# A change to a kernel

A Trainium2 kernel in raw Bass. Each change is traced through the code before it is run; then its result is given, and at the end why.

## The inputs

From the reference program:

~~~python
kernel_name = 'mk_recurrent_d1_jaxref_r4_177763'
_drawn_inputs = setup_inputs
def setup_inputs(seed: int=0):
    np.random.seed(seed)
    _w = jnp.asarray
    def _L0_attn_setup():
        import jax, jax.numpy as jnp
        import numpy as np
        D_INNER = 512
        D_STATE = 16
        DT_RANK = 128
        BATCH = 2
        SEQLEN = 512
        key = jax.random.key(seed)
        ks = jax.random.split(key, 5)
        x = jax.random.normal(ks[0], (BATCH, SEQLEN, D_INNER), dtype=jnp.float32)
        x_proj_w = jax.random.normal(ks[1], (DT_RANK + 2 * D_STATE, D_INNER), dtype=jnp.float32) * (1.0 / np.sqrt(D_INNER))
        dt_proj_w = jax.random.normal(ks[2], (D_INNER, DT_RANK), dtype=jnp.float32) * (1.0 / np.sqrt(DT_RANK))
        dt_proj_b = jax.random.normal(ks[3], (D_INNER,), dtype=jnp.float32) * 0.1
        a_init = jnp.broadcast_to(jnp.arange(1, D_STATE + 1, dtype=jnp.float32)[None, :], (D_INNER, D_STATE))
        A_log = jnp.log(a_init)
        D_param = jnp.ones((D_INNER,), dtype=jnp.float32)
        return {'x': x, 'x_proj_w': x_proj_w, 'dt_proj_w': dt_proj_w, 'dt_proj_b': dt_proj_b, 'A_log': A_log, 'D_param': D_param}
    _L0_attn_in = _L0_attn_setup()
    def _L0_ffn_setup():
        import jax, jax.numpy as jnp
        import numpy as np
        N, S, D = (8, 512, 512)
        O = 512
        E = 8
        K = 2
        key = jax.random.key(seed)
        ks = jax.random.split(key, 5)
        scale_in = 1.0 / np.sqrt(D)
        x = jax.random.normal(ks[0], (N, S, D), dtype=jnp.float32)
        gate_w = jax.random.uniform(ks[1], (D, E), dtype=jnp.float32, minval=-scale_in, maxval=scale_in)
        gate_b = jax.random.uniform(ks[2], (E,), dtype=jnp.float32, minval=-scale_in, maxval=scale_in)
        expert_w = jax.random.uniform(ks[3], (E, D, O), dtype=jnp.float32, minval=-scale_in, maxval=scale_in)
        expert_b = jax.random.uniform(ks[4], (E, O), dtype=jnp.float32, minval=-scale_in, maxval=scale_in)
        return {'x': x, 'gate_w': gate_w, 'gate_b': gate_b, 'expert_w': expert_w, 'expert_b': expert_b}
    _L0_ffn_in = _L0_ffn_setup()
    _d = {'L0_attn_x': _L0_attn_in['x'], 'L0_attn_x_proj_w': _L0_attn_in['x_proj_w'], 'L0_attn_dt_proj_w': _L0_attn_in['dt_proj_w'], 'L0_attn_dt_proj_b': _L0_attn_in['dt_proj_b'], 'L0_attn_A_log': _L0_attn_in['A_log'], 'L0_attn_D_param': _L0_attn_in['D_param'], 'L0_ffn_gate_w': _L0_ffn_in['gate_w'], 'L0_ffn_gate_b': _L0_ffn_in['gate_b'], 'L0_ffn_expert_w': _L0_ffn_in['expert_w'], 'L0_ffn_expert_b': _L0_ffn_in['expert_b']}
    _x0 = _d['L0_attn_x']
    _d['L0_attn_x'] = jax.random.normal(jax.random.fold_in(jax.random.key(seed), 1), (16, 512, 512), dtype=_x0.dtype)
    del _x0
    return _d
def setup_inputs(seed=0):
    import zlib
    import numpy as np
    out = dict(_drawn_inputs(seed))
    spreads = {'L0_attn_D_param': (1.0, 0.2)}
    factors = {}
    for name, (base, spread) in spreads.items():
        noise = np.random.default_rng([zlib.crc32(name.encode()), seed]).standard_normal(out[name].shape)
        drawn = base * np.exp(spread * noise) if base else spread * noise
        out[name] = jnp.asarray(drawn.astype(out[name].dtype))
    for name, factor in factors.items():
        out[name] = (out[name] * factor).astype(out[name].dtype)
    return out
~~~

## The kernel

This version passes the check below. Parts that the changes do not touch are left out, as marked.

~~~python
from contextlib import ExitStack
import concourse.bass as bass
from concourse import mybir
ALU = mybir.AluOpType
ACT = mybir.ActivationFunctionType
AXIS = mybir.AxisListType
F32 = mybir.dt.float32
F32R = mybir.dt.float32r
U32 = mybir.dt.uint32
P = 128
LN_EPS = 1e-5
DA_BANKS = 3
D_SLOTS = 4
QUAD = 4
STEPS = {2: "Z1", 9: "Z2", 16: "NT0", 18: "NT1", 20: "NT2", 22: "NT3", 24: "NX0", 26: "NX1", 28: "Z3",
         35: "NK", 40: "NR", 41: "NS", 46: "NZ0"}
LEAD_STEPS = ["NT0", "NT1", "NT2", "NT3", "NX0", "NX1", "NR", "NS", "NZ0", "NK"]
ORDER = list(STEPS.values())
COPY_LAG = 6
DELTA_LAG = 10
DVE_LAG = 6
STATS_AT = 2
ROOT_AT = 8
NEWTON_AT = 8
APPLY_AT = 11
GATE_AT = 32
RANK_AT = 38
XD_AT = 11
XD_ADD_AT = 1
POOL_C = (1, 2, 1, 1, 1, 1, 1, 1, 2, 1, 1, 1, 1, 1, 2, 2)
TILES = 15
TILE_AT = {8 + (i * 36) // 10: i for i in range(TILES)}
TURN_LEAD = 4
EVAC_LAG = 1
RELU_LAG = 7
SIG_AT = (29, 31, 45, 47)
OUT_AT = (28, 31, 44, 47)
FIRST_AT = {3: (0, 1), 4: (2, 3)}
SECOND_AT = {5: (0, 1), 6: (2, 3)}
SCATTER_AT = {10: (0, 1), 11: (2, 3, 4), 12: (5, 6, 7)}
STORE_LAG = RELU_LAG + 1
ROWS_AT = (57, 60)
FIRST_ROWS_AT = (5, 6)
def build(nc, x, xw, dw, db, alog, dpar, gw, gb, ew, eb, out):
    B, T, D = x.shape
    R = dw.shape[0]
    N = alog.shape[2]
    E = gw.shape[1]
    DT, TT = D // P, T // P
    UNITS = DT * N
    NQ = N // QUAD
    QUADS = DT * NQ
    PROJ = R + 2 * N + E
    BLK = 2 * TT
    WRING = 3
    CONST = 5 + TILES + E
    CONST_P = CONST + E + 4
    ND = [QUAD - c for c in POOL_C]
    DVE_C = sum(ND)
    ctx = ExitStack()
    with ctx:
        def sb(name, shape, dt=F32):
            return ctx.enter_context(nc.sbuf_tensor(name, shape, dt))
        def psum(name, shape):
            return ctx.enter_context(nc.psum_tensor(name, shape, F32))
        def sem(name):
            return ctx.enter_context(nc.semaphore(name))
        bc_dram = nc.dram_tensor("bc_rows", (B, 2 * N * T), F32, kind="Internal").ap()
        xs_dram = [nc.dram_tensor(f"xs_rows{i}", (TILES * P, D), F32, kind="Internal").ap() for i in range(2)]
        ys_dram = [nc.dram_tensor(f"ys_rows{i}", (TILES * P, D), F32, kind="Internal").ap() for i in range(2)]
        scan_ps = psum("scan_ps", [P, DA_BANKS, T])
        y_ps = psum("y_ps", [P, 2, TT, P])
        xt_ps = psum("xt_ps", [P, DT, P])
        z_ps = psum("z_ps", [P, D])
        proj_ps = psum("proj_ps", [P, T])
        ident = sb("ident", [P, P])
# ... lines 77 to 88 left out
        gb_sb = sb("gb_sb", [P, E])
        eb_sb = sb("eb_sb", [P, D], F32R)
        w_sb = sb("w_sb", [P, WRING, DT, D])
        xn = sb("xn", [P, TT, D])
        stats = sb("stats", [P, TT, 6])
# ... lines 94 to 126 left out
        expert_u = sb("expert_u", [P, 2, TILES], U32)
        expert_hot = sb("expert_hot", [P, 2, TILES], F32R)
        row_f = sb("row_f", [P, BLK])
        row_u = sb("row_u", [P, 2, BLK], U32)
        xs = sb("xs", [P, 2, D])
        xsT = sb("xsT", [P, 2, DT, P])
        r_sb = sb("r_sb", [P, 2, D])
        acc = sb("acc", [P, TT, D])
# ... lines 135 to 137 left out
        x_in = sem("x_in")
        w_in = [sem(f"w_in{r}") for r in range(WRING)]
        b_in = [sem(f"b_in{q}") for q in range(NQ)]
        c_in = [sem(f"c_in{q}") for q in range(NQ)]
        xo_in = [sem("xo_in0"), sem("xo_in1")]
        xs_in = [sem("xs_in0"), sem("xs_in1")]
# ... lines 144 to 185 left out
        xst_ready = sem("xst_ready")
        z_done = sem("z_done")
        r_ready = sem("r_ready")
        sig_step = sem("sig_step")
        sig_ready = sem("sig_ready")
        out_step = sem("out_step")
        out_sum = sem("out_sum")
        def from_start(count):
            return max(count, 0) if isinstance(count, int) else count
        def is_last(b):
            return isinstance(b, int) and b == B - 1
        def is_first(b):
            return isinstance(b, int) and b == 0
        def step_no(b, name):
            if b is None:
                return LEAD_STEPS.index(name)
            order = [s for s in ORDER if s[0] != "N"] if is_last(b) else ORDER
            return b * len(ORDER) + (len(LEAD_STEPS) + order.index(name))
        def next_step(b, name):
            return step_no(None, name) if is_first(b) else step_no(b - 1, name)
        def delta_step(b, dt):
            return next_step(b, "NZ0") if dt == 0 else step_no(b, f"Z{dt}")
        def back(j, ring):
            return ring if j >= ring else j + UNITS - max(i for i in range(UNITS) if i % ring == j)
        def on_dve(j):
            return j % QUAD < ND[j // QUAD]
        def dve_no(b, j):
            return b * DVE_C + (sum(ND[:j // QUAD]) + j % QUAD)
        def quad_no(b, q):
            return b * QUADS + q
        def tile_no(b, i):
            return b * TILES + i
        def in_ring(pair, par, i):
            return pair * TILES + (par * TILES + i) // 2
        block = ctx.enter_context(nc.Block())
        def over_batches(eng, body):
            body(0, 0, 0)
            body(1, 1, 0)
            with eng.Fori(1, B // 2 - 1) as i:
                body(i * 2, 0, i)
                body(i * 2 + 1, 1, i)
            body(B - 2, 0, B // 2 - 1)
            body(B - 1, 1, B // 2 - 1)
        @block.sync
        def _(sp):
            def load_x(b):
                if b > 0:
                    sp.wait_ge(proj_done, next_step(b - 1, "NT3") + 1)
                    sp.wait_ge(sorted_st, b * BLK * 16)
                sp.dma_start(xn[:], x[b].rearrange("(t p) d -> p t d", p=P)).then_inc(x_in, 16)
            def zero_rows(i):
                for t in range(0, TILES, TT):
                    n = min(TT, TILES - t)
                    sp.dma_start(xs_dram[i][t * P:(t + n) * P, :].rearrange("(t p) d -> p t d", p=P),
                                 acc[:, 0:n, :]).then_inc(zero_st, 16)
            def send_bc(b):
                sp.wait_ge(proj_used, next_step(b, "NS") + 1)
                sp.dma_start(bc_dram[bass.ds(b, 1), :].rearrange("a (r t) -> (a r) t", t=T),
                             bc_row[:]).then_inc(bc_out, 16)
            def load_bc(b, q, which):
                dst, s, base = (b_sb, b_in, 0) if which == "b" else (c_sb, c_in, N * T)
                src = bc_dram[bass.ds(b, 1), base + q * QUAD * T:base + (q + 1) * QUAD * T]
                src = src.rearrange("a f -> (a f)").partition_broadcast(P)
                sp.dma_start(dst[:, q * QUAD:(q + 1) * QUAD, :].rearrange("p n t -> p (n t)"),
                             src).then_inc(s[q], 16)
            def next_b(b, q):
                sp.wait_ge(dbx_ready, quad_no(b, QUADS - NQ + q) + 1)
                load_bc(b + 1, q, "b")
            def next_c(b, q):
                sp.wait_ge(pp_ready, quad_no(b, QUADS - NQ + q) + 1)
                load_bc(b + 1, q, "c")
            def load_w(b, i):
                g = tile_no(b, i)
                sp.wait_ge(tiles_ready, b + 1)
                sp.wait_ge(z_done, from_start(g - WRING + 1))
                e = sp.value_load(expert_u[0:1, b % 2, i:i + 1], min_val=0, max_val=E - 1)
                sp.dma_start(w_sb[:, i % WRING], ew[bass.ds(e, 1)].rearrange("a (c k) o -> k (a c) o", k=P)
                             ).then_inc(w_in[i % WRING], 16)
            def load_xo(b, tt):
                sp.wait_ge(out_sum, from_start(b * TT + tt - 1))
                sp.dma_start(xo[:, tt % 2], x[b, tt * P:(tt + 1) * P, :]).then_inc(xo_in[tt % 2], 16)
            def store_out(b, tt):
                sp.wait_ge(out_sum, b * TT + tt + 1)
                sp.dma_start(out[b, tt * P:(tt + 1) * P, :], acc[:, tt]).then_inc(out_st[tt], 16)
            load_x(0)
            for dst, src in ((xwg_sb[:, :, 0:R + 2 * N], xw.rearrange("(c k) r -> k c r", k=P)), (dw_sb[:], dw),
                             (db_sb[:], db), (a_sb[:], alog), (dpar_sb[:], dpar),
                             (xwg_sb[:, :, R + 2 * N:], gw.rearrange("(c k) e -> k c e", k=P)),
                             (gb_sb[:], gb.rearrange("a e -> (a e)").partition_broadcast(P)),
                             (s_sb[0:E, 0, 0, :], eb), (s_sb[32:32 + E, 0, 0, :], eb)):
                sp.dma_start(dst, src).then_inc(w_const, 16)
            sp.wait_ge(acc_zero, 1)
            zero_rows(0)
            send_bc(0)
            sp.wait_ge(bc_out, 16)
            for q in range(NQ):
                load_bc(0, q, "b")
                load_bc(0, q, "c")
            zero_rows(1)
            load_w(0, 0)
            load_w(0, 1)
            load_x(1)
            for b in range(B):
                nxt = b < B - 1
                for i in range(TILES):
                    if i + 2 < TILES:
                        load_w(b, i + 2)
                    elif nxt:
                        load_w(b + 1, i + 2 - TILES)
                    if b > 0:
                        if i < NQ - 1:
                            next_c(b - 1, i + 1)
                        if i == 4:
                            load_xo(b - 1, 0)
                            load_xo(b - 1, 1)
                        if i == 9:
                            store_out(b - 1, 0)
                            load_xo(b - 1, 2)
                            store_out(b - 1, 1)
                            load_xo(b - 1, 3)
                        if i == 12:
                            store_out(b - 1, 2)
                    if nxt:
                        if i == 11:
                            send_bc(b + 1)
                        if i == 12:
                            sp.wait_ge(bc_out, (b + 2) * 16)
                            next_b(b, 0)
                        if i == 13:
                            next_b(b, 1)
                            if b > 0:
                                store_out(b - 1, 3)
                            if b < B - 2:
                                load_x(b + 2)
                        if i == 14:
                            next_b(b, 2)
                            next_b(b, 3)
                            next_c(b, 0)
            store_out(B - 2, 3)
            for tt in range(TT):
                load_xo(B - 1, tt)
                if tt >= 1:
                    store_out(B - 1, tt - 1)
            store_out(B - 1, TT - 1)
            for tt in range(TT):
                sp.wait_ge(out_st[tt], B * 16)
        @block.gpsimd
        def _(pool):
            nc.gpsimd.memset(ident[:], 0.0).then_inc(const_p, 1)
            nc.gpsimd.memset(pick_f[:], 0.0).then_inc(const_p, 1)
            nc.gpsimd.memset(tri[:], 1.0).then_inc(const_p, 1)
            nc.gpsimd.memset(ones[:], 1.0).then_inc(const_p, 1)
            nc.gpsimd.memset(seg[:], 1.0).then_inc(const_p, 1)
            for i in range(TILES):
                nc.gpsimd.memset(iota[:, i:i + 1], float(i)).then_inc(const_p, 1)
            for e in range(E):
                nc.gpsimd.memset(thr[:, e:e + 1], float(e * P)).then_inc(const_p, 1)
            pool.wait_ge(const_p, CONST)
            for e in range(E):
                nc.gpsimd.memset(seg[:, e * BLK:e * BLK + 1], 0.0).then_inc(const_p, 1)
            nc.gpsimd.affine_select(out=ident[:], in_=ident[:], compare_op=ALU.not_equal, fill=1.0,
                                    base=0, pattern=[[-1, P]], channel_multiplier=1).then_inc(const_p, 1)
            nc.gpsimd.affine_select(out=tri[:], in_=tri[:], compare_op=ALU.is_gt, fill=0.0,
                                    base=0, pattern=[[1, P]], channel_multiplier=-1).then_inc(const_p, 1)
            nc.gpsimd.affine_select(out=pick_f[:], in_=pick_f[:], compare_op=ALU.not_equal, fill=1.0,
                                    base=0, pattern=[[-1, E]], channel_multiplier=1).then_inc(const_p, 1)
            pool.wait_ge(const_p, CONST + E + 3)
            nc.gpsimd.affine_select(out=pick_f[:], in_=pick_f[:], compare_op=ALU.not_equal, fill=1.0,
                                    base=-32, pattern=[[-1, E]], channel_multiplier=1).then_inc(const_p, 1)
            def dbx_quad(b, j):
                dt, q = j // NQ, j % NQ
                if q == 0:
                    pool.wait_ge(u_ready, b * DT + dt + 1)
                if dt == 0:
                    pool.wait_ge(b_in[q], (b + 1) * 16)
                pool.wait_ge(scanned, from_start((quad_no(b, j) - 1) * QUAD))
                nc.gpsimd.tensor_tensor(dbx[:, j % 2], b_sb[:, q * QUAD:(q + 1) * QUAD, :],
                                        u_sb[:, dt % 2, :].unsqueeze(1).to_broadcast([P, QUAD, T]),
                                        ALU.mult).then_inc(dbx_ready, 1)
            def times_c_quad(b, q):
                no = quad_no(b, q)
                if q < NQ:
                    pool.wait_ge(c_in[q], (b + 1) * 16)
                pool.wait_ge(scanned, (no + 1) * QUAD)
                pool.wait_ge(p_ready, dve_no(b, q * QUAD + ND[q] - 1) + 1)
                pool.wait_ge(pp_used, from_start(no - 1))
                n = (q % NQ) * QUAD + ND[q]
                nc.gpsimd.tensor_tensor(pp_sb[:, q % 2, 0:POOL_C[q]], h_sb[:, q % 2, 0:POOL_C[q]],
                                        c_sb[:, n:n + POOL_C[q], :], ALU.mult).then_inc(pp_ready, 1)
            def scatter(b, par, blks):
                if 0 in blks:
                    pool.wait_ge(rows_ready, b + 1)
                    pool.wait_ge(xn_ready, (b + 1) * TT)
                    pool.wait_ge(xt_done, from_start((b - 1) * TILES))
                    pool.wait_ge(zero_st, 2 * 4 * 16)
                    nc.gpsimd.tensor_tensor(pool_pad[:, 0:1], ones[:, 0:1], ones[:, 0:1], ALU.mult)
                for blk in blks:
                    nc.gpsimd.indirect_dma_start(
                        xs_dram[par], bass.IndirectOffsetOnAxis(ap=row_u[:, par, blk:blk + 1], axis=0),
                        xn[:, blk % TT, :], None).then_inc(sorted_st, 16)
            def gather_first(b, par, pair, tts):
                if 0 in tts:
                    pool.wait_ge(ys_out[0], in_ring(pair, par, TILES + 1) * 16)
                    pool.wait_ge(ys_out[1], in_ring(pair, par, TILES) * 16)
                for tt in tts:
                    pool.wait_ge(out_st[tt], b * 16)
                nc.gpsimd.tensor_tensor(pool_pad[:, 1 + tts[0] // 2:2 + tts[0] // 2], ones[:, 0:1], ones[:, 0:1], ALU.mult)
                for tt in tts:
                    nc.gpsimd.indirect_dma_start(
                        acc[:, tt, :], None, ys_dram[par],
                        bass.IndirectOffsetOnAxis(ap=row_u[:, par, tt:tt + 1], axis=0)).then_inc(acc_in[tt], 16)
            def gather_second(b, par, tts):
                for tt in tts:
                    pool.wait_ge(acc_in[tt], b * 32 + 16)
                nc.gpsimd.tensor_tensor(pool_pad[:, 3 + tts[0] // 2:4 + tts[0] // 2], ones[:, 0:1], ones[:, 0:1], ALU.mult)
                for tt in tts:
                    nc.gpsimd.indirect_dma_start(
                        acc[:, tt, :], None, ys_dram[par],
                        bass.IndirectOffsetOnAxis(ap=row_u[:, par, TT + tt:TT + tt + 1], axis=0),
                        compute_op=ALU.add).then_inc(acc_in[tt], 16)
            def batch(b, par, pair):
                before = pair if par else pair - 1
                for j in range(QUADS):
                    dbx_quad(b, j)
                    if is_first(b) and j == 1:
                        scatter(0, 0, range(BLK))
# ... lines 412 to 428 left out
        def _(act):
            def ln_root(b):
                act.wait_ge(bn_done, b * 8 + 3)
                nc.scalar.activation(rstd[:], vpe[:], ACT.Ln).then_inc(ln_act, 1)
                act.wait_ge(ln_act, b * 2 + 1)
                nc.scalar.activation(rstd[:], rstd[:], ACT.Exp, scale=-0.5).then_inc(ln_act, 1)
            def ln_apply(b, tt):
                act.wait_ge(bn_done, (b + 1) * 8)
                nc.scalar.activation(xn[:, tt, :], xn[:, tt, :], ACT.Identity, scale=rstd[:, tt:tt + 1],
                                     bias=shift[:, tt:tt + 1]).then_inc(xn_ready, 1)
            def copy_t(b, par, dt, no):
                act.wait_ge(proj_done, no + 1)
                if dt == 0:
                    act.wait_ge(u_ready, from_start((b - 1) * DT))
                    act.wait_ge(xd_ready, from_start((b - 1) * DT))
                nc.scalar.activation(xT[:, par, dt, :], proj_ps[:], ACT.Copy).then_inc(proj_used, 1)
            def copy_tok(b, pair, no):
                act.wait_ge(proj_done, no + 1)
                act.wait_ge(hot_ready, b)
                nc.scalar.activation(tok[:, 2 * pair:2 * pair + 2, :],
                                     proj_ps[:, 0:2 * PROJ].rearrange("p (t r) -> p t r", r=PROJ),
                                     ACT.Copy).then_inc(proj_used, 1)
            def copy_dun(no):
                act.wait_ge(proj_done, no + 1)
                nc.scalar.activation(dun[:], proj_ps[:], ACT.Copy).then_inc(proj_used, 1)
            def copy_bc(b, no):
                act.wait_ge(proj_done, no + 1)
                act.wait_ge(bc_out, b * 16)
                nc.scalar.activation(bc_row[:], proj_ps[0:2 * N, :], ACT.Copy).then_inc(proj_used, 1)
            def softplus(b, dt, no):
                k = b * DT + dt
                act.wait_ge(proj_done, no + 1)
                act.wait_ge(dbx_ready, from_start((k - 1) * NQ))
                bias = db_sb[:, dt:dt + 1]
                exp_part = u_sb[:, dt % 2, :]
                nc.scalar.activation(exp_part, proj_ps[:], ACT.Abs, bias=bias).then_inc(sp_step, 1)
                nc.scalar.activation(proj_ps[:], proj_ps[:], ACT.Relu, bias=bias).then_inc(sp_max, 1)
                act.wait_ge(sp_step, k * 2 + 1)
                nc.scalar.activation(exp_part, exp_part, ACT.Exp, scale=-1.0).then_inc(sp_step, 1)
                act.wait_ge(sp_step, k * 2 + 2)
                nc.scalar.activation(exp_part, exp_part, ACT.Ln, bias=1.0).then_inc(sp_ready, 1)
            def keep_delta(b, dt):
                act.wait_ge(u_ready, b * DT + dt + 1)
                nc.scalar.activation(delta[:, dt % 2, :], proj_ps[:], ACT.Copy).then_inc(proj_used, 1)
            def times_d(b, par, dt):
                act.wait_ge(proj_used, next_step(b, f"NT{dt}") + 1)
                act.wait_ge(xd_used, b * DT + dt)
                nc.scalar.activation(xD[:], xT[:, par, dt, :], ACT.Copy,
                                     scale=dpar_sb[:, dt:dt + 1]).then_inc(xd_ready, 1)
# ... lines 478 to 490 left out
            def copy_y(b, par, dt):
                k = b * DT + dt
                act.wait_ge(p_used, dve_no(b, dt * N + N - QUAD + ND[dt * NQ + NQ - 1] - 1) + 1)
                act.wait_ge(pp_used, (k + 1) * NQ)
                act.wait_ge(out_sum, from_start((b - 1) * TT))
                nc.scalar.activation(s_sb[:, par, :, dt * P:(dt + 1) * P], y_ps[:, dt % 2],
                                     ACT.Copy).then_inc(y_used, 1)
            def keep_turned(b, par, i):
                g = tile_no(b, i)
                act.wait_ge(xt_done, g + 1)
                act.wait_ge(z_done, from_start(g - 1))
                nc.scalar.activation(xsT[:, (par * TILES + i) % 2], xt_ps[:], ACT.Copy).then_inc(xst_ready, 1)
            def tile_relu(b, par, pair, i):
                slot = (par * TILES + i) % 2
                act.wait_ge(z_done, tile_no(b, i) + 1)
                act.wait_ge(ys_out[slot], in_ring(pair, par, i) * 16)
                nc.scalar.activation(r_sb[:, slot], z_ps[:], ACT.Relu, scale=0.5).then_inc(r_ready, 1)
            def load_rows(b, par, i):
                slot = (par * TILES + i) % 2
                act.wait_ge(xt_done, from_start(tile_no(b, i) - 1))
                if i < 2:
                    act.wait_ge(sorted_st, (b + 1) * BLK * 16)
                nc.scalar.dma_start(xs[:, slot], xs_dram[par][i * P:(i + 1) * P, :]).then_inc(xs_in[slot], 16)
            def store_rows(b, par, i):
                slot = (par * TILES + i) % 2
                act.wait_ge(r_ready, tile_no(b, i) + 1)
                if i == 0:
                    for tt in range(TT):
                        act.wait_ge(acc_in[tt], from_start((b - 1) * 32))
                nc.scalar.dma_start(ys_dram[par][i * P:(i + 1) * P, :], r_sb[:, slot]).then_inc(ys_out[slot], 16)
            def sigmoid(b, tt, copied):
                act.wait_ge(y_used, copied)
                c = b * TT * 2 + tt * 2
                z = y_ps[:, tt // 2].rearrange("p t q -> p (t q)")
                act.wait_ge(acc_in[tt], (b + 1) * 32)
                act.wait_ge(out_sum, from_start(b * TT + tt))
                nc.scalar.activation(z, acc[:, tt], ACT.Exp, scale=-1.0).then_inc(sig_step, 1)
                act.wait_ge(sig_step, c + 1)
                nc.scalar.activation(z, z, ACT.Ln, bias=1.0).then_inc(sig_step, 1)
                act.wait_ge(sig_step, c + 2)
                nc.scalar.activation(z, z, ACT.Exp, scale=-1.0).then_inc(sig_ready, 1)
# ... lines 532 to 548 left out
            def batch(b, par, pair):
                nxt = not is_last(b)
                for j in range(UNITS):
# ... lines 552 to 578 left out
                    if j % N == XD_AT and j // N < DT - 1:
                        times_d(b, par, j // N + 1)
                    if j - EVAC_LAG in TILE_AT:
                        keep_turned(b, par, TILE_AT[j - EVAC_LAG])
                        if TILE_AT[j - EVAC_LAG] + 2 < TILES:
                            load_rows(b, par, TILE_AT[j - EVAC_LAG] + 2)
                    if j in FIRST_ROWS_AT and is_first(b):
                        load_rows(0, 0, FIRST_ROWS_AT.index(j))
                    if j in ROWS_AT and nxt:
                        load_rows(b + 1, 1 - par, ROWS_AT.index(j))
                    if j - RELU_LAG in TILE_AT:
                        tile_relu(b, par, pair, TILE_AT[j - RELU_LAG])
                    if j - RELU_LAG + UNITS in TILE_AT and not is_first(b):
                        tile_relu(b - 1, 1 - par, pair if par else pair - 1, TILE_AT[j - RELU_LAG + UNITS])
                    if j - STORE_LAG in TILE_AT:
                        store_rows(b, par, TILE_AT[j - STORE_LAG])
                    if j - STORE_LAG + UNITS in TILE_AT and not is_first(b):
                        store_rows(b - 1, 1 - par, TILE_AT[j - STORE_LAG + UNITS])
                    if j % N == 12:
                        if j >= N:
# ... lines 599 to 605 left out
            for j in range(STORE_LAG + 1):
                if j < RELU_LAG and j - RELU_LAG + UNITS in TILE_AT:
                    tile_relu(B - 1, 1, B // 2 - 1, TILE_AT[j - RELU_LAG + UNITS])
                if j < STORE_LAG and j - STORE_LAG + UNITS in TILE_AT:
                    store_rows(B - 1, 1, TILE_AT[j - STORE_LAG + UNITS])
            copy_y(B - 1, 1, DT - 1)
            for tt in range(TT):
                sigmoid(B - 1, tt, B * DT)
        @block.vector
        def _(dve):
            def ln_stats(b, tt):
                dve.wait_ge(x_in, (b + 1) * 16)
                nc.vector.bn_stats(stats[:, tt, :], xn[:, tt, :]).then_inc(bn_done if tt == TT - 1 else bn_part, 1)
            def ln_var(b):
                dve.wait_ge(bn_part, (b + 1) * (TT - 1))
                dve.wait_ge(bn_done, b * 8 + 1)
                nc.vector.memset(pad[:], 0.0)
                for tt in range(TT):
                    last = nc.vector.bn_aggr(mv[:, tt, :], stats[:, tt, :])
                last.then_inc(bn_done, 1)
                dve.wait_ge(bn_done, b * 8 + 2)
                nc.vector.tensor_scalar(vpe[:], mv[:, :, 1], LN_EPS, None, ALU.add).then_inc(bn_done, 1)
# ... lines 628 to 640 left out
            def delta_u(b, par, dt):
                k = b * DT + dt
                dve.wait_ge(sp_ready, k + 1)
                dve.wait_ge(sp_max, k + 1)
                nc.vector.tensor_tensor(proj_ps[:], proj_ps[:], u_sb[:, dt % 2, :], ALU.add).then_inc(d_sum, 1)
                dve.wait_ge(d_sum, k + 1)
                dve.wait_ge(proj_used, next_step(b, f"NT{dt}") + 1)
                nc.vector.tensor_tensor(u_sb[:, dt % 2, :], proj_ps[:], xT[:, par, dt, :],
                                        ALU.mult).then_inc(u_ready, 1)
            GATE_CHAIN = 5
            def gate(b):
                dve.wait_ge(proj_used, next_step(b, "NX1") + 1)
                c = b * GATE_CHAIN
                nc.vector.tensor_tensor(logit[:], tok[:, :, R + 2 * N:],
                                        gb_sb[:].unsqueeze(1).to_broadcast([P, TT, E]), ALU.add).then_inc(gate_step, 1)
                dve.wait_ge(gate_step, c + 1)
                nc.vector.memset(pad[:], 0.0)
# ... lines 658 to 667 left out
                dve.wait_ge(gate_step, c + 4)
                nc.vector.tensor_tensor(hot[:, :, 0:TT], iota[:, 0:E].unsqueeze(2).to_broadcast([P, E, TT]),
                                        topf[:, :, 0].unsqueeze(1).to_broadcast([P, E, TT]),
                                        ALU.is_equal).then_inc(gate_step, 1)
                nc.vector.tensor_tensor(hot[:, :, TT:BLK], iota[:, 0:E].unsqueeze(2).to_broadcast([P, E, TT]),
                                        topf[:, :, 1].unsqueeze(1).to_broadcast([P, E, TT]),
                                        ALU.is_equal).then_inc(hot_ready, 1)
            RANK_CHAIN = 9
            def rank(b, par):
# ... lines 677 to 683 left out
                dve.wait_ge(rank_step, c + 1)
                nc.vector.tensor_tensor(over[:], by_expert[:, :, BLK - 1].unsqueeze(2).to_broadcast([P, E, E]),
                                        thr[:].unsqueeze(1).to_broadcast([P, E, E]), ALU.is_gt).then_inc(rank_step, 1)
                dve.wait_ge(rank_step, c + 2)
                nc.vector.tensor_reduce(tiles_of[:], over[:], AXIS.X, ALU.add).then_inc(rank_step, 1)
# ... lines 689 to 692 left out
                nc.vector.tensor_tensor(tiles_from[:], tiles_to[:], tiles_of[:], ALU.subtract).then_inc(rank_step, 1)
                nc.vector.tensor_tensor(upto[:], tiles_to[:].unsqueeze(1).to_broadcast([P, TILES, E]),
                                        iota[:].unsqueeze(2).to_broadcast([P, TILES, E]), ALU.is_le
                                        ).then_inc(rank_step, 1)
                dve.wait_ge(rank_step, c + 5)
                nc.vector.scalar_tensor_tensor(place[:], tiles_from[:].unsqueeze(2).to_broadcast([P, E, BLK]),
                                               float(P), by_expert, ALU.mult, ALU.add).then_inc(rank_step, 1)
                dve.wait_ge(rank_step, c + 7)
# ... lines 701 to 709 left out
                nc.vector.tensor_copy(expert_u[:, par, :], expert_f[:]).then_inc(tiles_ready, 1)
                nc.vector.tensor_scalar(expert_hot[:, par, :], expert_f[:], pidx[:, 0:1], None,
                                        ALU.is_equal).then_inc(ehot_ready, 1)
                dve.wait_ge(place_hot, b + 1)
# ... lines 714 to 732 left out
            def times_c(b, j):
                dt, n = j // N, j % N
                u = b * UNITS + j
                dve.wait_ge(scanned, u + 1)
                if dt == 0 and n % QUAD == 0:
                    dve.wait_ge(c_in[n // QUAD], (b + 1) * 16)
                dve.wait_ge(p_used, from_start(dve_no(b, j) - D_SLOTS + 1))
                nc.vector.tensor_tensor(p_sb[:, dve_no(0, j) % D_SLOTS, :], scan_ps[:, j % DA_BANKS, :], c_sb[:, n, :],
                                        ALU.mult).then_inc(p_ready, 1)
            def combine(b, par, tt):
                c = b * TT * 2 + tt * 2
                z = y_ps[:, tt // 2].rearrange("p t q -> p (t q)")
                dve.wait_ge(sig_ready, b * TT + tt + 1)
                dve.wait_ge(acc_in[tt], (b + 1) * 32)
                nc.vector.tensor_tensor(z, z, acc[:, tt], ALU.mult).then_inc(out_step, 1)
                dve.wait_ge(y_used, (b + 1) * DT)
                dve.wait_ge(out_step, c + 1)
                nc.vector.tensor_tensor(z, z, s_sb[:, par, tt], ALU.mult).then_inc(out_step, 1)
                dve.wait_ge(out_step, c + 2)
                dve.wait_ge(xo_in[tt % 2], (b * 2 + tt // 2 + 1) * 16)
                nc.vector.tensor_tensor(acc[:, tt], z, xo[:, tt % 2], ALU.add).then_inc(out_sum, 1)
            nc.vector.memset(acc[:], 0.0).then_inc(acc_zero, 1)
            for tt in range(TT):
                ln_stats(0, tt)
            ln_var(0)
            ln_newton(0)
            dve.wait_ge(a_exp, 1)
            nc.vector.tensor_scalar(a_sb[:], a_sb[:], -1.0, None, ALU.mult).then_inc(a_ready, 1)
            dve.wait_ge(const_p, CONST_P)
            nc.vector.scalar_tensor_tensor(pick_f[:], iota[:, 0:E], 1.0, pick_f[:], ALU.add, ALU.mult).then_inc(eb_step, 1)
            nc.vector.memset(eb_sb[:].bitcast(F32), 0.0).then_inc(eb_step, 1)
            dve.wait_ge(eb_step, 2)
            dve.wait_ge(w_const, 9 * 16)
            nc.vector.tensor_reduce(pidx[:], pick_f[:], AXIS.X, ALU.add).then_inc(eb_step, 1)
            for lo in (0, 32):
                nc.vector.tensor_copy(eb_sb[lo:lo + E, :], s_sb[lo:lo + E, 0, 0, :]).then_inc(eb_step, 1)
            dve.wait_ge(eb_step, 5)
            nc.vector.tensor_scalar(pidx[:], pidx[:], -1.0, None, ALU.add).then_inc(eb_step, 1)
            nc.vector.tensor_tensor(eb_sb[32:32 + E, :], s_sb[32:32 + E, 0, 0, :], eb_sb[32:32 + E, :].bitcast(F32),
                                    ALU.subtract).then_inc(eb_step, 1)
            delta_u(0, 0, 0)
            gate(0)
            dve.wait_ge(eb_step, 7)
            rank(0, 0)
            def batch(b, par, pair):
                nxt = not is_last(b)
                for j in range(UNITS):
                    scan(b, j)
                    if nxt:
                        if j in (STATS_AT, STATS_AT + 1):
                            ln_stats(b + 1, 2 * (j - STATS_AT))
                            ln_stats(b + 1, 2 * (j - STATS_AT) + 1)
                        if j == STATS_AT + 2:
                            ln_var(b + 1)
                        if j == NEWTON_AT:
                            ln_newton(b + 1)
                        if j == GATE_AT:
                            gate(b + 1)
                        if j == RANK_AT:
                            rank(b + 1, 1 - par)
                    name = STEPS.get(j - DVE_LAG)
                    if name and name[0] == "Z":
                        delta_u(b, par, int(name[1]))
                    if name == "NZ0" and nxt:
                        delta_u(b + 1, 1 - par, 0)
                    if j in OUT_AT and not is_first(b):
                        combine(b - 1, 1 - par, OUT_AT.index(j))
                    if j >= 1 and on_dve(j - 1):
                        times_c(b, j - 1)
            over_batches(dve, batch)
            for tt in range(TT):
                combine(B - 1, 1, tt)
        @block.tensor
        def _(pe):
            def bank_free(no):
                pe.wait_ge(proj_used, no)
            def turn_x(b, dt, no):
                bank_free(no)
                if dt == 0:
                    pe.wait_ge(xn_ready, (b + 1) * TT)
                for tt in range(TT):
                    last = nc.tensor.matmul(proj_ps[:, tt * P:(tt + 1) * P], xn[:, tt, dt * P:(dt + 1) * P],
                                            ident[:], start=True, stop=True, is_transpose=True)
                last.then_inc(proj_done, 1)
            def x_proj_gate(par, half, no):
                bank_free(no)
                for tt in (2 * half, 2 * half + 1):
                    for c in range(DT):
                        last = nc.tensor.matmul(proj_ps[:, (tt % 2) * PROJ:(tt % 2 + 1) * PROJ],
                                                xT[:, par, c, tt * P:(tt + 1) * P], xwg_sb[:, c, :],
                                                start=(c == 0), stop=(c == DT - 1))
                last.then_inc(proj_done, 1)
            def turn_tok(lo, hi, no):
                bank_free(no)
                for tt in range(TT):
                    last = nc.tensor.matmul(proj_ps[0:hi - lo, tt * P:(tt + 1) * P], tok[:, tt, lo:hi],
                                            ident[:], start=True, stop=True, is_transpose=True)
                last.then_inc(proj_done, 1)
            def count_rows(b, no):
                bank_free(no)
                pe.wait_ge(hot_ready, b + 1)
                flat = hot[:].rearrange("p e k -> p (e k)")
                nc.tensor.matmul(proj_ps[:, 0:E * BLK], tri[:], flat, start=True, stop=True)
                nc.tensor.matmul(proj_ps[:, E * BLK:2 * E * BLK], ones[:, 0:1].to_broadcast([P, P]), flat,
                                 start=True, stop=True).then_inc(proj_done, 1)
            def dt_proj(dt, no):
                bank_free(no)
                nc.tensor.matmul(proj_ps[:], dw_sb[:, dt * P:(dt + 1) * P], dun[:],
                                 start=True, stop=True).then_inc(proj_done, 1)
            def turn_rows(b, par, pair, i):
                g = tile_no(b, i)
                slot = (par * TILES + i) % 2
                pe.wait_ge(xs_in[slot], (in_ring(pair, par, i) + 1) * 16)
                pe.wait_ge(xst_ready, g)
                for c in range(DT):
                    last = nc.tensor.matmul(xt_ps[:, c, :], xs[:, slot, c * P:(c + 1) * P], ident[:],
                                            start=True, stop=True, is_transpose=True)
                last.then_inc(xt_done, 1)
            def tile(b, par, i):
                g = tile_no(b, i)
                slot = (par * TILES + i) % 2
                pe.wait_ge(xst_ready, g + 1)
                pe.wait_ge(w_in[i % WRING], (b * (TILES // WRING) + i // WRING + 1) * 16)
                if i == 0:
                    pe.wait_ge(ehot_ready, b + 1)
                pe.wait_ge(r_ready, g)
                for c in range(DT):
                    nc.tensor.matmul(z_ps[:], xsT[:, slot, c, :], w_sb[:, i % WRING, c, :],
                                     start=(c == 0), stop=False)
                nc.tensor.matmul(z_ps[:], expert_hot[:, par, i:i + 1].to_broadcast([P, P]), eb_sb[:],
                                 start=False, stop=True).then_inc(z_done, 1)
            def add_y(b, j):
                dt, n = j // N, j % N
                k = b * DT + dt
                y = y_ps[:, dt % 2]
                if n == 0:
                    pe.wait_ge(y_used, from_start(k - 1))
                    if dt >= 2:
                        pe.wait_ge(out_sum, from_start(b * TT - TT + 2 * (dt - 1)))
                pe.wait_ge(p_ready, dve_no(b, j) + 1)
                slot = dve_no(0, j) % D_SLOTS
                for tt in range(TT):
                    last = nc.tensor.matmul(y[:, tt, :], p_sb[:, slot, tt * P:(tt + 1) * P], ident[:],
                                            start=(n == 0 and tt == 0), stop=False, is_transpose=True,
                                            skip_group_check=True)
                last.then_inc(p_used, 1)
                if n == XD_ADD_AT:
                    pe.wait_ge(xd_ready, k + 1)
                    for tt in range(TT):
                        last = nc.tensor.matmul(y[:, tt, :], xD[:, tt * P:(tt + 1) * P], ident[:],
                                                start=False, stop=False, is_transpose=True,
                                                skip_group_check=True)
                    last.then_inc(xd_used, 1)
            def add_y_quad(b, q):
                y = y_ps[:, (q // NQ) % 2]
                pe.wait_ge(pp_ready, quad_no(b, q) + 1)
                for i in range(POOL_C[q]):
                    for tt in range(TT):
                        last = nc.tensor.matmul(y[:, tt, :], pp_sb[:, q % 2, i, tt * P:(tt + 1) * P], ident[:],
                                                start=False, stop=(q % NQ == NQ - 1 and i == POOL_C[q] - 1),
                                                is_transpose=True, skip_group_check=True)
                last.then_inc(pp_used, 1)
            def steps_for(name, b, par, no):
                if name[:2] == "NT":
                    turn_x(b, int(name[2]), no)
                elif name[:2] == "NX":
                    x_proj_gate(par, int(name[2]), no)
                elif name == "NR":
                    turn_tok(0, R, no)
                elif name == "NS":
                    turn_tok(R, R + 2 * N, no)
                elif name == "NK":
                    count_rows(b, no)
                elif name == "NZ0":
                    dt_proj(0, no)
            pe.wait_ge(const_p, CONST_P)
            pe.wait_ge(eb_step, 7)
            for name in LEAD_STEPS:
                if name == "NX0":
                    pe.wait_ge(w_const, 9 * 16)
                steps_for(name, 0, 0, step_no(None, name))
            def batch(b, par, pair):
                for j in range(UNITS):
                    name = STEPS.get(j)
                    if name and name[0] == "N":
                        if not is_last(b):
                            steps_for(name, b + 1, 1 - par, step_no(b, name))
                    elif name:
                        dt_proj(int(name[1]), step_no(b, name))
                    if j + TURN_LEAD in TILE_AT:
                        turn_rows(b, par, pair, TILE_AT[j + TURN_LEAD])
                    if j in TILE_AT:
                        tile(b, par, TILE_AT[j])
                    if on_dve(j):
                        add_y(b, j)
                    if j % QUAD == 2:
                        q = j // QUAD - 2
                        if q >= 0:
                            add_y_quad(b, q)
                        elif not is_first(b):
                            add_y_quad(b - 1, q + QUADS)
            over_batches(pe, batch)
            for q in (QUADS - 2, QUADS - 1):
                add_y_quad(B - 1, q)
_SHAPES = {"out": (16, 512, 512)}
def kernel(L0_attn_x, L0_attn_x_proj_w, L0_attn_dt_proj_w, L0_attn_dt_proj_b, L0_attn_A_log, L0_attn_D_param,
           L0_ffn_gate_w, L0_ffn_gate_b, L0_ffn_expert_w, L0_ffn_expert_b):
    import numpy as np
    import concourse.bacc as bacc
    from concourse import mybir as mb
    from concourse.bass_utils import run_bass_kernel_spmd
    def lay(a):
        return np.ascontiguousarray(a)
    def by_tile(a):
        a = np.asarray(a)
        return lay(np.moveaxis(a.reshape(a.shape[0] // 128, 128, *a.shape[1:]), 0, 1))
    arrays = {
        "x": lay(L0_attn_x),
        "xw": lay(np.asarray(L0_attn_x_proj_w).T),
        "dw": lay(np.asarray(L0_attn_dt_proj_w).T),
        "db": by_tile(L0_attn_dt_proj_b),
        "alog": by_tile(L0_attn_A_log),
        "dpar": by_tile(L0_attn_D_param),
        "gw": lay(L0_ffn_gate_w),
        "gb": lay(np.asarray(L0_ffn_gate_b).reshape(1, -1)),
        "ew": lay(L0_ffn_expert_w),
        "eb": lay(L0_ffn_expert_b),
    }
    nc = bacc.Bacc("TRN2", target_bir_lowering=False, num_devices=1, dynamic_dma_scratch_size=4096)
    args = [nc.dram_tensor(f"in_{n}", a.shape, mb.dt.from_np(a.dtype), kind="ExternalInput").ap()
            for n, a in arrays.items()]
    out = nc.dram_tensor("out", _SHAPES["out"], mb.dt.float32, kind="ExternalOutput").ap()
    build(nc, *args, out)
    r = run_bass_kernel_spmd(nc, [{f"in_{n}": a for n, a in arrays.items()}], core_ids=[0])
    return r.results[0]["out"]
~~~

## The check

Each version is built for the chip and then run in the instruction-level simulator with its race detector on. The run must end, and the outputs must be finite and agree with the reference within bounds. A version can fail by a data race, a semaphore race, a deadlock, NaN or inf, wrong values, a read of memory that it has not written, or a refusal by the build. The simulator fills memory that was never written with NaN and refuses most reads of bytes that still belong to an earlier tile. The race detector takes semaphore waits and drains, with what follows from them, as order. Queue order serves between TensorE's matmuls and transposes, except in the row-tile case below; on another engine it does not order a compute instruction's write after an earlier compute instruction's read, whatever the distance. It also counts as data races, when nothing orders them, two engines on one PSUM bank and 32-partition quadrant, reads included; two matmuls from different row tiles of one tiling mode into one bank and quadrant; and two Pool instructions in which different Q7 cores both read or both write the same 16 partitions, the cores being counted from each operand's start partition. A wait on an engine's compute instruction covers its earlier compute instructions. Most reads of SBUF or PSUM bytes last written under another tensor's name are refused, padding included.

## Change 1, to the kernel above

~~~diff
--- before.py
+++ after.py
@@ -293,12 +293,14 @@
                     elif nxt:
                         load_w(b + 1, i + 2 - TILES)
                     if b > 0:
-                        if i < NQ - 1:
-                            next_c(b - 1, i + 1)
+                        if i == 0:
+                            next_c(b - 1, 1)
+                            next_c(b - 1, 2)
+                            next_c(b - 1, 3)
                         if i == 4:
                             load_xo(b - 1, 0)
                             load_xo(b - 1, 1)
-                        if i == 9:
+                        if i == 8:
                             store_out(b - 1, 0)
                             load_xo(b - 1, 2)
                             store_out(b - 1, 1)
@@ -848,19 +850,24 @@
                     last = nc.tensor.matmul(xt_ps[:, c, :], xs[:, slot, c * P:(c + 1) * P], ident[:],
                                             start=True, stop=True, is_transpose=True)
                 last.then_inc(xt_done, 1)
-            def tile(b, par, i):
+            def tile(b, par, i, part):
                 g = tile_no(b, i)
                 slot = (par * TILES + i) % 2
+                if part == 1:
+                    for c in (DT - 2, DT - 1):
+                        nc.tensor.matmul(z_ps[:], xsT[:, slot, c, :], w_sb[:, i % WRING, c, :], start=False, stop=False,
+                                         skip_group_check=True)
+                    nc.tensor.matmul(z_ps[:], expert_hot[:, par, i:i + 1].to_broadcast([P, P]), eb_sb[:],
+                                     start=False, stop=True, skip_group_check=True).then_inc(z_done, 1)
+                    return
                 pe.wait_ge(xst_ready, g + 1)
                 pe.wait_ge(w_in[i % WRING], (b * (TILES // WRING) + i // WRING + 1) * 16)
                 if i == 0:
                     pe.wait_ge(ehot_ready, b + 1)
                 pe.wait_ge(r_ready, g)
-                for c in range(DT):
-                    nc.tensor.matmul(z_ps[:], xsT[:, slot, c, :], w_sb[:, i % WRING, c, :],
-                                     start=(c == 0), stop=False)
-                nc.tensor.matmul(z_ps[:], expert_hot[:, par, i:i + 1].to_broadcast([P, P]), eb_sb[:],
-                                 start=False, stop=True).then_inc(z_done, 1)
+                for c in (0, 1):
+                    nc.tensor.matmul(z_ps[:], xsT[:, slot, c, :], w_sb[:, i % WRING, c, :], start=(c == 0), stop=False,
+                                     skip_group_check=True)
             def add_y(b, j):
                 dt, n = j // N, j % N
                 k = b * DT + dt
@@ -922,7 +929,9 @@
                     if j + TURN_LEAD in TILE_AT:
                         turn_rows(b, par, pair, TILE_AT[j + TURN_LEAD])
                     if j in TILE_AT:
-                        tile(b, par, TILE_AT[j])
+                        tile(b, par, TILE_AT[j], 0)
+                    if j - 1 in TILE_AT:
+                        tile(b, par, TILE_AT[j - 1], 1)
                     if on_dve(j):
                         add_y(b, j)
                     if j % QUAD == 2:
~~~

### Trace

1. Hunks in order.
 - SP, `i < NQ - 1`: the c loads for q = 1, 2, 3 (`c_sb`, `c_in[q]`, gated by `pp_ready`) move from i = 0, 1, 2 to i = 0.
 - SP, `i == 9` becomes `i == 8`: stores of acc tiles 0 and 1, loads of xo for tt 2 and 3 (`out_sum`, `out_st`, `xo_in`).
 - PE, `tile` gains `part`: part 0 holds the waits and chunks 0, 1; part 1 holds chunks 2, 3, the bias matmul and the `z_done` increment. All into `z_ps`, now with `skip_group_check=True`.
 - PE, batch: part 0 at j in TILE_AT, part 1 at j + 1, before `add_y(b, j)`.

2. Loop coverage. TILE_AT keys are 8, 11, 15, 18, 22, 26, 29, 33, 36, 40, 44, 47, 51, 54, 58. Part 1 therefore falls at 9, 12, 16, 19, 23, 27, 30, 34, 37, 41, 45, 48, 52, 55, 59. Gaps are 3 or 4, so part 1 of one tile always precedes part 0 of the next, and 59 < 64, so no part 1 is lost at a batch edge or in the Fori. `z_done` still gains exactly one per tile.

3. Does anything between the parts disturb the open sum in `z_ps`? PSUM holds scan 3 banks, y 2, xt 1, z 1, proj 1: eight, with z alone in its bank (512 fp32 = 2 KiB). Between parts come `add_y` and `add_y_quad` (y banks) and a step into `proj_ps`. The Trainium skill's PSUM page states that a first matmul clears bits of its own 2 KiB bank only, so z's bits stay set. Only c == 0 starts; chunks 1, 2, 3 and the bias accumulate. Groups in the y banks already stay open across other matmuls with the same `skip_group_check` flag, so the keyword and the interleaving are already accepted forms. Operands and dtypes are unchanged.

4. Do part 1's reads keep their protection, having no waits of their own? `xsT` slot: `keep_turned` for tile g waits `z_done >= g - 1`, that is tiles through g - 2, which is the previous user of the slot, and the count now comes after chunks 2, 3. `w_sb`: `load_w` for g waits `z_done >= g - 2`, so tile g - 3 is finished. `z_ps`: part 0 waits `r_ready >= g`, and ACT reads only after `z_done >= g + 1`. The data arrivals (`xst_ready`, `w_in`, `ehot_ready`) are awaited in part 0 on the same queue; the tensor-engine page says matmuls run in program order. No race; the last increment covers the earlier matmuls.

5. Can the later `z_done` close a cycle? New predecessors of tile i's `z_done` are `add_y(t)`, any `add_y_quad` at t, and any step or turn at t + 1. Turns occur at 4, 7, 11, 14, 18, 22, 25, 29, 32, 36, 40, 43, 47, 50, 54: none at a part 1 index. Steps that coincide: 9 (Z2), 16 (NT0), 41 (NS). Each must be free of tile i.

6. j = 9, Z2 before tile 0's part 1. `bank_free` needs Z1's `keep_delta`; with DELTA_LAG 10 that is taken as ACT j = 12 (the call site is left out). ACT by then: `keep_turned` of tile 1 at j = 12 waits `z_done >= 15b`, no tile of this batch. `tile_relu(0)` is at j = 15. `load_rows(3)` at 12 needs turns 0 and 1 (PE j = 4, 7). No cycle.

7. j = 16, NT0 before tile 2's part 1. It needs Z2's `keep_delta`, about ACT j = 19, and `xn_ready` for the next batch. ACT to j = 19: relu of tile 1 at 18 (part 1 at PE 12); `keep_turned(3)` at 19 needs tiles 0 and 1 and turn 3 (PE j = 14); `load_rows(5)` at 19 needs four turns, also done by 14. Tile 2's relu is at 22. x for the next batch was requested in the preceding SP batch. No cycle.

8. j = 41, NS before tile 9's part 1. It needs NR's `copy_dun`, about ACT j = 46. ACT to 46: relu of tile 8 at 43 (part 1 at PE 37); `keep_turned(10)` at 45 waits `z_done >= 15b + 9`, tiles 0..8; `load_rows(12)` needs eleven turns, the last at PE 40. Tile 9's relu is at 47, one unit later. This is the tightest place, and it closes. ACT 46 may also need DVE past 44, where `combine(b-1, 2)` wants xo for tt 2: that load now sits at i = 8 behind `load_w(b, 10)`, which needs tiles 0..7, part 1 of tile 7 being at PE 34. Closed.

9. Now `add_y(t)`. At t = 8, `add_y(8)` needs `times_c(8)`, which needs `c_in[2]`. With the old placement that load followed `load_w(b, 3)`, waiting for tile 0's `z_done`, now after `add_y(8)`: a cycle. The SP hunk moves it: at i = 0 the only prior wait on `z_done` is in `load_w(b, 2)`, `z_done >= 15b`, all previous tiles. `c_in[3]`, wanted at unit 12, is likewise free of tiles 0 and 1. The cycle is avoided.

10. Can SP's earlier wait for pp quads 13, 14, 15 of batch b - 1 hang by delaying `load_w(b, 3)`? Weights for tiles 0..2 are requested already; tile 3 is first used at PE j = 18. Quad 15 needs `scanned` through batch b - 1, `p_ready` of unit 61, and `pp_used` through quad 13 (PE j = 62 of b - 1). Pool's batch order is left out in part, but the gathers shown wait on `ys_out` of tile 14 (ACT j = 2 of b) and stores of batch b - 2, the last issued at SP i = 13 earlier. None needs tile 3. Even if Pool has first to make `dbx_quad(b, 2)` or `(b, 3)`, units 0..7 of batch b need only `c_in[0]` and `c_in[1]`; the latter follows quad 13 as before. PE consumes quads 14 and 15 at j = 2 and 6. Closed.

11. Are the overwritten c rows finished? `next_c(b-1, q)` waits for pp quad 12 + q, whose Pool instruction waited for `p_ready` of that quad's last DVE unit. Both readers of those rows are done, and each `c_in[q]` has a single DMA in flight. Closed by `sp.wait_ge(pp_ready, quad_no(b, QUADS - NQ + q) + 1)`.

12. SP at i = 8: `store_out(b-1, 0)` and `(b-1, 1)` wait for combines at DVE 28 and 31. SP arrives after tile 7, PE 34, whose earlier `add_y` units already need DVE that far. The combines' xo for tt 0, 1 came at i = 4. `load_xo` for 2 waits `out_sum` +1, for 3 waits +2, so xo slots are free. Stores read acc after their own sums. Closed.

13. Remaining between-part work: `add_y(33)` carries the D term; `times_d` for dt 2 is at ACT j = 27. `add_y_quad` at t = 18, 22, 26, 54, 58 takes quads 2, 3, 4, 11, 12. Pool's gathers and scatters before these wait on previous-batch tiles, on `rows_ready` and `xn_ready`, not on the open tile. SP's next-batch work at i = 11..14 follows tiles 10..13 (part 1 at 45, 48, 52, 55), while its consumers are in the next batch. The last batch lacks N steps and has fewer edges. No cycle appears.

14. Weighing: values, races and legality close on `z_done`, `r_ready` and separate banks. The riskiest item is the later `z_done` with steps at 9, 16 and 41; `act.wait_ge(z_done, from_start(g - 1))` and RELU_LAG = 7 close it, and the moved c loads break the one cycle that the split would create. What remains is the left-out order in ACT and Pool. The forecast is a pass.

Verdict before the run: it passes the check (chance of passing: 87 in 100).

### Result

The version passed the check. It also gave the right result on a Trainium2 chip.

## Why change 1 passed

A near version deadlocked:

~~~text
DeadlockException: Deadlock detected!
simulate(): machine quiescent with 45 timeline(s) still parked — deadlock:
  core 0 I-13230: parked on SemWait { wait: SyncWait { sync_type: semaphore, id: 160, ant_name: Some("p_ready"), wait_mode: sem_ge_imm, wait_value: Some(50), wait_reg: None }, receive_overhead_ns: 29 }
  core 0 I-394: parked on SemWait { wait: SyncWait { sync_type: semaphore, id: 167, ant_name: Some("z_done"), wait_mode: sem_ge_imm, wait_value: Some(16), wait_reg: None },
~~~

From that version to this one:

~~~diff
--- before.py
+++ after.py
@@ -294,10 +294,12 @@
                         load_w(b + 1, i + 2 - TILES)
                     if b > 0:
-                        if i < NQ - 1:
-                            next_c(b - 1, i + 1)
+                        if i == 0:
+                            next_c(b - 1, 1)
+                            next_c(b - 1, 2)
+                            next_c(b - 1, 3)
                         if i == 4:
                             load_xo(b - 1, 0)
                             load_xo(b - 1, 1)
-                        if i == 9:
+                        if i == 8:
                             store_out(b - 1, 0)
                             load_xo(b - 1, 2)
~~~

The weakest place is the wait of `add_y(1, 8)`, which now stands between the two parts of the first tile of batch 1, at j = 8 and j = 9. `add_y` needs `times_c(1, 8)`, and that waits on `c_in[2]` for the second load.

The near version still has `if i < NQ - 1: next_c(b - 1, i + 1)`. There `next_c(0, 2)` stands at i = 1, behind `load_w(1, 3)`, whose wait is `z_done` >= 18 - 2 = 16, that is, the first tile of batch 1 complete. Its increment is in part 1, behind `add_y(1, 8)`. This closes the cycle.

The message agrees. `DVE_C` is 44 and unit 8 is the sixth DVE unit of its batch, so `add_y` waits for 44 + 5 + 1 = 50 on `p_ready`. The two printed waits, `p_ready` 50 and `z_done` 16, are likely I-13230 on TensorE and I-394 on SP.

`next_c(b - 1, 2)` at `if i == 0:` follows `load_w(1, 2)`, which wants `z_done` 15, and `next_c(b - 1, 1)`, which waits on `pp_ready`; neither needs a tile of batch 1. Before the split, all of the tile preceded `add_y(8)`, which protected the old placement. The deciding rule comes from the code: a queue's wait holds whatever stands behind it.

The trace in hindsight. The forecast was right. Step 9 decided it: it named the cycle over `c_in[2]`, `load_w(b, 3)` and the first tile's `z_done`, which the near version's message then showed. The PE indices, the eight banks, the turn indices, the step coincidences 9, 16 and 41, and the quad numbers recount as written. Steps 6 to 8 rested on left-out ACT call sites, read from `COPY_LAG` and `DELTA_LAG`; steps 10 and 13 on the partly left-out Pool order. The pass settles these for this version in the checker, and the chip run also gave the right result. Whether the move from `i == 9` to `i == 8` was needed by itself is not run; step 8's count does not show that it was.

To carry over. When a matmul group is split around other waiting work, its completion increment comes later: follow every wait on that semaphore to the loads queued behind it, and check that none feeds the work now placed between the parts.
